# A change to a kernel

A Trainium2 kernel in raw Bass. Each change is traced through the code before it is run; then its result is given, and at the end why.

## The inputs

From the reference program:

~~~python
kernel_name = 'mk_seq_postln_d1_jaxref_r8_99d7b2'
~~~

The reference program's inputs, by name, type and shape:

~~~text
L0_attn_x: float32 [32, 256, 128]
L0_attn_qkv_w: float32 [384, 128]
L0_attn_qkv_b: float32 [384]
L0_attn_proj_w: float32 [128, 128]
L0_attn_proj_b: float32 [128]
L0_ffn_ln1_w: float32 [128]
L0_ffn_c_attn_w: float32 [128, 384]
L0_ffn_c_proj_w: float32 [128, 128]
L0_ffn_ln2_w: float32 [128]
L0_ffn_router_w: float32 [128, 8]
L0_ffn_w1: float32 [128, 2048]
L0_ffn_w2: float32 [2048, 128]
~~~

## The kernel

This version passes the check below. Parts that the changes do not touch are left out, as marked.

~~~python
import numpy as np
import concourse.bass as bass
from concourse import mybir
from contextlib import ExitStack
C = 128
SEQ, T = 32, 256
H, HD = 16, 8
E, F = 8, 256
P = 128
QUADS, J = 4, 4
PAIR = 2 * T
PAIRS = SEQ * T // PAIR
TILES = PAIR // P
NF = E * F // P
DATA = 3 * 32
ROWS = DATA + H
MSCALE = 64.0
# ... lines 18 to 20 left out
SCALE = HD ** -0.5
class Ring:
    def __init__(self, slots, base):
        self.slots, self.base, self.used = slots, base, 0
    def next(self):
# ... lines 26 to 31 stand in the diff
    def __call__(self, per, k):
        return self.i * per + (self.off * per + k + 1)
    def raw(self, per, k):
# ... lines 35 to 83 stand in the diff
    ALU, ACT, AX = mybir.AluOpType, mybir.ActivationFunctionType, mybir.AxisListType
    x_v = x.rearrange("(n t p) c -> n p t c", t=TILES, p=P)
    out_v = out.rearrange("(n t p) c -> n p t c", t=TILES, p=P)
    ctx = ExitStack()
    with ctx:
        def sb(name, shape, dt=f32):
            return ctx.enter_context(nc.sbuf_tensor(name, shape, dt))
        def sem(name):
            return ctx.enter_context(nc.semaphore(name))
        hid = sb("hid", [P, NF, PAIR])
# ... lines 94 to 102 left out
        projs = {"A": sb("proj_as", [P, C]), "B": sb("proj_bs", [P, C])}
# ... lines 104 to 106 left out
        lnw = {"B": sb("ln1s", [P, 1]), "M": sb("ln2s", [P, 1])}
# ... lines 108 to 111 left out
        epsc = sb("epsc", [P, TILES])
        halfc = sb("halfc", [P, TILES])
        order = sb("order", [P, TILES, E])
        L = {}
        for s in "AB":
            L[s] = dict(
# ... lines 118 to 125 left out
                u=sb(f"u{s}", [P, QUADS, T]),
                rec=sb(f"rec{s}", [P, 2, H]),
                o=sb(f"o{s}", [P, TILES, C]),
                scratch=nc.dram_tensor(f"scratch{s}", [2, 2, P, PAIR], f16, kind="Internal").ap(),
            )
            L[s]["ot"] = L[s]["o"][:, :, :].rearrange("p t c -> p (t c)")
# ... lines 132 to 138 stand in the diff
        x12 = sb("x12", [P, TILES, C])
        zm = sb("zm", [P, TILES, C])
        xsm = sb("xsm", [P, 2, PAIR], f16)
        tmp = sb("tmp", [P, 2, 4, C])
        part = sb("part", [P, 2, C])
        half = sb("half", [P, C])
# ... lines 145 to 147 left out
        mv = {k: sb(f"mv{k}", [P, TILES, 2]) for k in ("a", "b", "m", "o")}
        ve = {k: sb(f"ve{k}", [P, TILES]) for k in ("a", "b", "m", "o")}
        rstd = {k: sb(f"rstd{k}", [P, TILES]) for k in ("a", "b", "m", "o")}
        lg = sb("lg", [P, TILES, E])
# ... lines 152 to 161 left out
        gate = sb("gate", [P, TILES, E])
        d_ps = [ctx.enter_context(nc.psum_tensor(f"d_ps{i}", [P, 512], f32)) for i in range(2)]
        a_ps = [ctx.enter_context(nc.psum_tensor(f"a_ps{i}", [P, 1024], f32)) for i in range(2)]
        u_ps = {s: ctx.enter_context(nc.psum_tensor(f"u_ps{s}", [P, 2, T], f32)) for s in "AB"}
        loaded = sem("loaded")
        rows_set = sem("rows_set")
        wait_carried = sem("wait_carried")
        consts = sem("consts")
        zeroed = sem("zeroed")
        split_w = sem("split_w")
# ... lines 172 to 201 stand in the diff
        masked = csem("masked")
# ... lines 203 to 229 stand in the diff
            def end(self):
                for s, k in self.k.items():
# ... lines 232 to 240 stand in the diff
                if hi - lo == 1:
                    turn(lo)
# ... lines 243 to 250 stand in the diff
            for dst, src in ((wa_f, w_a), (bcol[:, :], b_cols), (wb_f, w_b),
                             (idf[:, :], ident), (ropes[:, :, :], rope), (bv[:, :], bv_row.partition_broadcast(P)),
                             (pb[:, :], pb_row.partition_broadcast(P)), (projs["A"][:, :], proj_a),
                             (masks[:, :], mask), (lnw["B"][:, :], ln1), (projs["B"][:, :], proj_b),
                             (lnw["M"][:, :], ln2), (rt_f, router), (w1_f, w1),
                             (w2s[:, :, :], w2)):
                sp.dma_start(dst, src).then_inc(loaded, 16)
# ... lines 258 to 274 stand in the diff
                    q_src, k_src = B["scratch"][0], B["scratch"][1]
                    for c, h in ((0, 0), (1, 0), (2, 1)):
                        sp.dma_start(B["qp"][32 * c:32 * c + 32, :, :],
                                     q_src[h].rearrange("(q r) n -> r q n", q=QUADS)).then_inc(Z["packed"], 16)
                    for c, h in ((0, 0), (1, 1), (2, 0)):
                        for j in range(J):
                            r = 32 * c + HD * j
                            sp.dma_start(B["kz"][r:r + HD, :, j, :],
# ... lines 283 to 305 stand in the diff
                pool.memset(order[:, :, e:e + 1], float(E - e))
            pool.memset(L["A"]["v"][:, :, :, :], 0.0).then_inc(consts, 1)
            pool.memset(L["B"]["v"][:, :, :, :], 0.0).then_inc(consts, 1)
            pool.wait_ge(consts, 4)
            for s in "AB":
# ... lines 311 to 336 stand in the diff
                    rsqrt("b")
                if (s, step) == ("M", "ln"):
                    rsqrt("m")
# ... lines 340 to 351 stand in the diff
                                       base=0, channel_multiplier=-1).then_inc(masked, 1)
# ... lines 353 to 359 stand in the diff
                    tm = tmp[:, n % 2]
                    pool.tensor_tensor(part[:, :, :], tm[:, 0:2, :], tm[:, 2:4, :], ALU.add).then_inc(pool_link["M"], 1)
                    pool.wait_ge(pool_link["M"], now.link("M"))
                    pool.tensor_tensor(half[:, :], part[:, 0, :], part[:, 1, :], ALU.add).then_inc(pool_link["M"], 1)
# ... lines 364 to 377 stand in the diff
                    slot, count = now.a.next()
                    n = 8 * b + u
                    act.wait_ge(a_full, count)
                    act.wait_ge(Z["pv_done"], t(16, n))
                    if s == "B" and u % 2:
# ... lines 383 to 396 stand in the diff
                    act.wait_ge(gate_done, t(1, 0))
                    act.activation(ed[:, :], diff[:, :], ACT.Exp).then_inc(ed_done, 1)
                if step == "up":
                    c, = args
# ... lines 401 to 415 stand in the diff
            pe.wait_ge(split_w, 8)
            def three(dst, wide, moving):
                for n, (a, b) in enumerate(((0, 0), (1, 0), (0, 1))):
                    last = pe.matmul(dst, wide(a), moving(b), start=n == 0, stop=n == 2)
                return last
            def turned(now, src):
                slot, count = now.d.next()
                pe.wait_ge(d_free, count)
# ... lines 424 to 431 stand in the diff
                        turned(now, xin)
                    else:
                        pe.wait_ge(z_done[s], t(1, 1))
# ... lines 435 to 441 stand in the diff
                        pe.wait_ge(d_free, count)
                        three(d_ps[slot][:, :], lambda a: w[:, a, g, :], lambda b: xs[:, b, :]).then_inc(d_full, 1)
                    slot, count = now.d.next()
                    pe.wait_ge(d_free, count)
# ... lines 446 to 448 left out
                    last.then_inc(d_full, 1)
                if step == "max":
                    b, q = args
                    B = L[s]
                    if b == 0 and q == 0:
                        pe.wait_ge(S[s]["packed"], t(PACKS, PACKS))
                    for qt in range(2):
# ... lines 456 to 464 left out
                        for h in range(2):
                            slot, count = now.d.next()
                            pe.wait_ge(d_free, count)
                            last = pe.matmul(d_ps[slot][:, :], wide, B["kz"][0:DATA, q, 2 * h:2 * h + 2, b * T:(b + 1) * T],
                                             start=True, stop=s == "A")
                            if s == "B":
                                last = pe.matmul(d_ps[slot][:, :].rearrange("p (j n) -> p j n", j=2)[:, :, P:T], big[:, :],
                                                 masks[:, :].unsqueeze(1).to_broadcast([P, 2, P]), start=False, stop=True)
# ... lines 473 to 479 stand in the diff
                        last = pe.transpose(d_ps[slot][0:H, qt * P:(qt + 1) * P], L[s]["mx"][:, b, qt, :], idf[:, :])
                    last.then_inc(d_full, 1)
                if step == "exp":
                    b, u = args
                    B = L[s]
                    q, kt = u // 2, u % 2
                    if u == 0:
                        pe.wait_ge(S[s]["mrows"][b], t(64, 64))
                    slot, count = now.a.next()
                    pe.wait_ge(a_free, count)
                    first = P if s == "B" and kt else 0
                    n = T - first
                    for j in range(J):
                        last = pe.matmul(a_ps[slot][:, j * n:(j + 1) * n], B["kz"][0:ROWS, q, j, b * T + kt * P:b * T + (kt + 1) * P],
                                         B["qp"][0:ROWS, q, b * T + first:(b + 1) * T], start=True, stop=True)
                    last.then_inc(a_full, 1)
                if step == "pv":
                    b, u = args
# ... lines 498 to 505 stand in the diff
                    for j in range(J):
                        last = pe.matmul(u_ps[s][32 * j:32 * j + 32, q % 2, first:T], B["v"][:, 2 * b + kt, J * q + j, :],
                                         B["pt"][:, u % 4, j, first:T], start=kt == 0, stop=kt == 1)
                    last.then_inc(Z["pv_done"], 1)
                if step == "ut":
                    b, qt = args
                    pe.wait_ge(S[s]["u_done"], t(4, 2 * b + 2))
                    slot, count = now.d.next()
                    pe.wait_ge(d_free, count)
                    for q in range(QUADS):
# ... lines 516 to 525 stand in the diff
                        last = pe.matmul(d_ps[slot][:, i * P:(i + 1) * P], L[s]["ot"][:, i * P:(i + 1) * P], projs[s][:, :],
# ... lines 527 to 533 stand in the diff
                        last = three(d_ps[slot][:, i * E:(i + 1) * E], lambda a: xsm[:, a, i * P:(i + 1) * P], lambda b: rts[:, b, :])
                    last.then_inc(d_full, 1)
                if step == "up":
                    c, = args
                    slot, count = now.a.next()
                    pe.wait_ge(a_free, count)
                    for k in range(2):
                        f = 2 * c + k
                        last = three(a_ps[slot][:, k * PAIR:(k + 1) * PAIR], lambda a: w1s[:, a, f * P:(f + 1) * P], lambda b: xsm[:, b, :])
                    last.then_inc(a_full, 1)
# ... lines 544 to 550 stand in the diff
                        for k in range(2):
                            f = 2 * (4 * g + e) + k
                            last = pe.matmul(d_ps[slot][:, e * C:(e + 1) * C], hid[:, f, tile * P:(tile + 1) * P], w2s[:, f, :],
                                             start=k == 0, stop=k == 1)
                    last.then_inc(d_full, 1)
            walk(pe, do)
        @block.vector
        def _(dve):
# ... lines 559 to 563 left out
            for f, hl in ((wa_f, lambda h: wa[:, h, :, :]), (wb_f, lambda h: wb[:, h, :, :]),
# ... lines 565 to 568 left out
                dve.tensor_tensor(hl(1), f, hl(0), ALU.subtract).then_inc(split_w, 1)
                k += 1
            dve.wait_ge(consts, 7)
            def ring(now):
# ... lines 573 to 586 stand in the diff
                    last.then_inc(stats_done[k], 1)
                def normalised(k, dst, src, done):
                    dve.wait_ge(rstd_done[k], t(1, 1))
                    for i in range(TILES):
                        last = dve.tensor_scalar(dst[:, i, :], src[:, i, :], mv[k][:, i, 0:1], rstd[k][:, i:i + 1], ALU.subtract, ALU.mult)
                    last.then_inc(done, 1)
# ... lines 593 to 631 stand in the diff
                    v = L[s]["v"]
                    for i in range(TILES):
                        src = ps[:, i * P:(i + 1) * P].rearrange("p (h d) -> p h d", d=HD)
                        if s == "A":
# ... lines 636 to 644 stand in the diff
                    for qt in range(2):
                        if s == "B" and qt == 0:
                            ps = ring(now)
                            dve.tensor_reduce(mx[:, b, 0, J * q:J * q + J], ps[:, :].rearrange("p (j n) -> p j n", j=J), AX.X, ALU.max).then_inc(d_free, 1)
                            continue
                        for h in range(2):
# ... lines 651 to 744 stand in the diff
                    tile, g = args
                    n = 2 * tile + g
# ... lines 747 to 755 stand in the diff
                    normalised("o", yout, acc, out_done)
            walk(dve, do, DVE_LINKS)
_INS = ["x", "w_a", "b_cols", "bv_row", "proj_a", "pb_row", "ln1", "w_b", "proj_b", "ln2", "router", "w1", "w2",
# ... lines 759 to 798 left out
    args = [nc.dram_tensor(f"in_{k}", arrays[k].shape, mybir.dt.from_np(arrays[k].dtype), kind="ExternalInput").ap() for k in _INS]
# ... lines 800 to 803 left out
~~~

## The check

Each version is built for the chip and then run in the instruction-level simulator with its race detector on. The run must end, and the outputs must be finite and agree with the reference within bounds. A version can fail by a data race, a semaphore race, a deadlock, NaN or inf, wrong values, a read of memory that it has not written, or a refusal by the build. The simulator fills memory that was never written with NaN and refuses most reads of bytes that still belong to an earlier tile. The race detector takes semaphore waits and drains, with what follows from them, as order. Queue order serves between TensorE's matmuls and transposes, except in the row-tile case below; on another engine it does not order a compute instruction's write after an earlier compute instruction's read, whatever the distance. It also counts as data races, when nothing orders them, two engines on one PSUM bank and 32-partition quadrant, reads included; two matmuls from different row tiles of one tiling mode into one bank and quadrant; and two Pool instructions in which different Q7 cores both read or both write the same 16 partitions, the cores being counted from each operand's start partition. A wait on an engine's compute instruction covers its earlier compute instructions. Most reads of SBUF or PSUM bytes last written under another tensor's name are refused, padding included.

## Change 1, to the kernel above

~~~diff
--- before.py
+++ after.py
@@ -26,6 +26,8 @@
         i = self.used
         self.used += 1
         return i % self.slots, self.base + (i + 1)
+    def freed(self, i):
+        return self.base + (i + 3)
 class Turn:
     def __init__(self, i, off):
         self.i, self.off = i, off
@@ -35,49 +37,63 @@
         return self.i * per + (self.off * per + k)
     def index(self):
         return self.i + self.off if self.off else self.i
-def stage_steps():
-    def attention(s):
-        steps = []
-        def maxima(b):
-            return [(s, "max", b, q) for q in range(QUADS)] + [(s, "mt", b)]
-        def weights(b):
-            out = []
-            for u in range(8):
-                out.append((s, "exp", b, u))
-                if u >= 2:
-                    out.append((s, "pv", b, u - 2))
-                if u == 6:
-                    out.append((s, "uev", b, 0))
-            return out + [(s, "pv", b, 6), (s, "pv", b, 7), (s, "uev", b, 1), (s, "ut", b, 0), (s, "ut", b, 1)]
-        steps += maxima(0)
-        steps += merge([weights(0), maxima(1)])
-        steps += weights(1)
-        return steps + [(s, "ot"), (s, "proj")]
-    a = [("A", "in"), ("A", "qkv"), ("A", "pack")] + attention("A") + [("A", "ln")]
-    b = [("B", "ln"), ("B", "in"), ("B", "qkv"), ("B", "pack")] + attention("B")
-    m = [("M", "ln"), ("M", "in"), ("M", "logits"), ("M", "route1"), ("M", "e2"), ("M", "route2")]
-    m += [("M", "up", c) for c in range(NF // 2)]
-    m += [("M", "down", t, g) for t in range(TILES) for g in range(2)]
-    m += [("M", "out")]
-    return {"A": a, "B": b, "M": m}
-def merge(lists):
+def merge(*lists):
     keyed = []
     for n, steps in enumerate(lists):
         keyed += [((k + 0.5) / len(steps), n, k, s) for k, s in enumerate(steps)]
     return [x[3] for x in sorted(keyed, key=lambda x: x[:3])]
-D_UNITS = {"A": 46, "B": 36, "M": 10}
-PACKS = 16 * (3 + 3 * J)
-A_UNITS = {"A": 16, "B": 16, "M": 8}
+def turn_steps():
+    def maxima(s, b):
+        return [(s, "max", b, q) for q in range(QUADS)] + [(s, "mt", b)]
+    def weights(s, b):
+        out = []
+        for u in range(8):
+            out.append((s, "exp", b, u))
+            if u >= 2:
+                out.append((s, "pv", b, u - 2))
+            if u == 6:
+                out.append((s, "uev", b, 0))
+        return out + [(s, "pv", b, 6), (s, "pv", b, 7), (s, "uev", b, 1), (s, "ut", b, 0), (s, "ut", b, 1)]
+    down = [("M", "down", t, g) for t in range(TILES) for g in range(2)]
+    route = [("M", k) for k in ("ln", "in", "logits", "route1", "e2", "route2")]
+    up = [("M", "up", c) for c in range(NF // 2)]
+    before_b = [("B", k) for k in ("ln", "in", "qkv", "pack")]
+    return (
+        merge(route + up, maxima("A", 0) + maxima("A", 1), before_b)
+        + merge(weights("A", 0) + weights("A", 1), maxima("B", 0) + merge(weights("B", 0), maxima("B", 1)), down[:5])
+        + merge([("A", "ot"), ("A", "proj"), ("A", "ln"), ("A0", "in"), ("A0", "qkv"), ("A0", "pack")],
+                weights("B", 1), down[5:] + [("M", "out")])
+        + [("B", "ot"), ("B", "proj")]
+    )
+SECTIONS = [
+    (0, 1, {"A0": 0}),
+    (1, 2, {"A0": 0, "A": -1}),
+    (2, 3, {"A0": 0, "A": -1, "B": -2}),
+    (3, PAIRS, {"A0": 0, "A": -1, "B": -2, "M": -3}),
+    (PAIRS, PAIRS + 1, {"A": -1, "B": -2, "M": -3}),
+    (PAIRS + 1, PAIRS + 2, {"B": -2, "M": -3}),
+    (PAIRS + 2, PAIRS + 3, {"M": -3}),
+]
+def d_units(s, step, *args):
+    if step == "max":
+        return 4 if s == "A" else 3
+    if step == "qkv":
+        return 5 if s == "A0" else 3
+    return int(step in ("in", "mt", "ut", "ot", "proj", "logits", "down"))
+def a_units(s, step, *args):
+    return int(step in ("exp", "up"))
 def sections():
-    stages = stage_steps()
     out = []
     for lo, hi, offs in SECTIONS:
-        lists = [stages[s] for s in "MBA" if s in offs]
-        out.append((lo, hi, offs, interleave(lists)))
+        steps = [x for x in turn_steps() if x[0] in offs]
+        d_at, a_at, nd, na = {}, {}, 0, 0
+        for x in steps:
+            d_at[x], a_at[x] = nd, na
+            nd, na = nd + d_units(*x), na + a_units(*x)
+        assert nd % 2 == 0 and na % 2 == 0
+        out.append((lo, hi, offs, steps, d_at, a_at, nd, na))
     return out
-SECTIONS = [(0, PAIRS, {"A": 0, "B": 0, "M": 0})]
-def interleave(lists):
-    return [x for l in lists[::-1] for x in l]
+PACKS = 16 * (3 + 3 * J)
 def program(nc, x, w_a, b_cols, bv_row, proj_a, pb_row, ln1, w_b, proj_b, ln2, router, w1, w2,
             ident, rope, mask, ones_rows, out):
     f32, f16 = mybir.dt.float32, mybir.dt.float16
@@ -132,7 +148,8 @@
         xin = sb("xin", [P, TILES, C])
         xpb = sb("xpb", [P, TILES, C])
         rot = sb("rot", [P, 4, PAIR])
-        ya = sb("ya", [P, TILES, C])
+        ya = xpb
+        x1r = sb("x1r", [P, TILES, C])
         x1 = sb("x1", [P, TILES, C])
         zb = sb("zb", [P, TILES, C])
         x2 = sb("x2", [P, TILES, C])
@@ -172,30 +189,22 @@
         d_full, d_free = sem("d_full"), sem("d_free")
         a_full, a_free = sem("a_full"), sem("a_free")
         counted = []
-        def csem(name):
-            counted.append(sem(name))
-            return counted[-1]
+        def csem(name, start=1):
+            counted.append((sem(name), start))
+            return counted[-1][0]
         x_loaded = csem("x_loaded")
         xpb_done = csem("xpb_done")
-        rot_done = csem("rot_done")
+        split_done = csem("split_done")
         out_stored = csem("out_stored")
         out_done = csem("out_done")
-        x1_done, x2_done = csem("x1_done"), csem("x2_done")
+        x1_done = csem("x1_done")
         S = {}
         for s in "AB":
-            S[s] = {k: csem(f"{k}_{s}") for k in (
-                "xs_done",
-                "split_done",
+            S[s] = {k: csem(f"{k}_{s}", 4 if k == "pv_done" else 1) for k in (
                 "stored",
                 "packed",
-                "v_done",
-                "mx_done",
-                "mt_done",
-                "exp_done",
                 "pv_done",
                 "u_done",
-                "o_done",
-                "ot_done",
             )}
             S[s]["mrows"] = [csem(f"mrows{b}_{s}") for b in range(2)]
         x12_done = csem("x12_done")
@@ -203,27 +212,29 @@
         z_done = {s: csem(f"z_done{s}") for s in "BM"}
         stats_done = {k: csem(f"stats_done_{k}") for k in ("a", "b", "m", "o")}
         rstd_done = {k: csem(f"rstd_done_{k}") for k in ("a", "b", "m", "o")}
-        xsm_done = csem("xsm_done")
         diff_done, ed_done, gate_done = csem("diff_done"), csem("ed_done"), csem("gate_done")
-        hid_done = csem("hid_done")
-        gated = csem("gated")
-        summed = csem("summed")
-        dve_link = {s: sem(f"dve_link_{s}") for s in "ABM"}
-        pool_link = {s: sem(f"pool_link_{s}") for s in "ABM"}
-        DVE_LINKS = {"A": 7, "B": 9, "M": 19}
-        POOL_LINKS = {"A": 5, "B": 1, "M": 18}
+        summed = csem("summed", 2)
+        dve_link = {s: sem(f"dve_link_{s}") for s in ("A0", "A", "B", "M")}
+        pool_link = {s: sem(f"pool_link_{s}") for s in ("A0", "A", "B", "M")}
+        DVE_LINKS = {"A0": 1, "A": 5, "B": 9, "M": 18}
+        POOL_LINKS = {"A0": 4, "A": 1, "B": 1, "M": 18}
         N_LOADS = 15
         plan = sections()
         class Now:
-            def __init__(self, i, lo, offs, base, links=None):
+            def __init__(self, i, section, base, links):
+                lo, _, offs, _, self.d_at, self.a_at, nd, na = section
                 self.turn = {s: Turn(i, o) for s, o in offs.items()}
-                nd = sum(D_UNITS[s] for s in offs)
-                na = sum(A_UNITS[s] for s in offs)
-                if isinstance(i, int):
-                    self.d, self.a = Ring(2, base[0]), Ring(2, base[1])
-                else:
-                    self.d, self.a = Ring(2, i * nd + (base[0] - lo * nd)), Ring(2, i * na + (base[1] - lo * na))
+                self.d = Ring(2, (i - lo) * nd + base[0] if isinstance(i, int) else i * nd + (base[0] - lo * nd))
+                self.a = Ring(2, (i - lo) * na + base[1] if isinstance(i, int) else i * na + (base[1] - lo * na))
                 self.per, self.k = links, {s: 0 for s in offs}
+            def d_done(self, *step, unit=0):
+                return self.d.freed(self.d_at[step] + unit)
+            def a_done(self, *step):
+                return self.a.freed(self.a_at[step])
+            def d_before(self):
+                return self.d.base + 2
+            def a_before(self):
+                return self.a.base + 2
             def link(self, s):
                 self.k[s] += 1
                 return self.turn[s].raw(self.per[s], self.k[s])
@@ -232,9 +243,10 @@
                     assert self.per is None or k == self.per[s], (s, k, self.per[s])
         def walk(eng, do, links=None):
             base = [0, 0]
-            for lo, hi, offs, steps in plan:
+            for section in plan:
+                lo, hi, _, steps, _, _, nd, na = section
                 def turn(i):
-                    now = Now(i, lo, offs, tuple(base), links)
+                    now = Now(i, section, tuple(base), links)
                     for step in steps:
                         do(now, *step)
                     now.end()
@@ -243,8 +255,8 @@
                 else:
                     with eng.Fori(lo, hi) as i:
                         turn(i)
-                base[0] += (hi - lo) * sum(D_UNITS[s] for s in offs)
-                base[1] += (hi - lo) * sum(A_UNITS[s] for s in offs)
+                base[0] += (hi - lo) * nd
+                base[1] += (hi - lo) * na
         block = ctx.enter_context(nc.Block())
         @block.sync
         def _(sp):
@@ -258,17 +270,22 @@
             sp.wait_ge(zeroed, 2)
             for s in "AB":
                 sp.dma_start(L[s]["kz"][DATA:ROWS, :, :, :], ones_rows).then_inc(rows_set, 16)
-            def do(now, s, step, *args):
-                t = now.turn[s]
-                if (s, step) == ("A", "in"):
-                    sp.wait_ge(S["A"]["xs_done"], t(1, 0))
+            def do(now, stage, step, *args):
+                t = now.turn[stage]
+                s = "A" if stage == "A0" else stage
+                if stage == "A0" and step == "in":
+                    sp.wait_ge(d_free, now.d_before())
                     sp.wait_ge(xpb_done, t(1, 0))
+                    sp.sem_inc(wait_carried, 1)
                     sp.dma_start(xin[:, :, :], x_v[t.index(), :, :, :]).then_inc(x_loaded, 16)
                 if step == "pack":
                     B, Z = L[s], S[s]
                     sp.wait_ge(Z["packed"], t(PACKS, 0))
                     for w in range(2):
-                        sp.wait_ge(Z["split_done"], t(2, w + 1))
+                        if s == "A":
+                            sp.wait_ge(split_done, t(2, w + 1))
+                        else:
+                            sp.wait_ge(d_free, now.d_done("B", "qkv", unit=w))
                         sp.dma_start(B["scratch"][w].rearrange("h p n -> p h n"), B["qs"][:, w, :, :]).then_inc(Z["stored"], 16)
                     sp.wait_ge(Z["pv_done"], t(16, 3))
                     sp.wait_ge(Z["stored"], t(32, 32))
@@ -283,23 +300,21 @@
                                          k_src[h].rearrange("(q j d) n -> j d q n", q=QUADS, j=J)[j]).then_inc(Z["packed"], 16)
                 if step == "mt":
                     b, = args
-                    sp.wait_ge(S[s]["mt_done"], t(2, b + 1))
+                    sp.wait_ge(d_free, now.d_done(s, "mt", b))
                     for q in range(QUADS):
                         sp.dma_start(L[s]["qp"][DATA:ROWS, q, b * T:(b + 1) * T], L[s]["mt"][:, b, :]).then_inc(S[s]["mrows"][b], 16)
                 if step == "out":
                     sp.wait_ge(out_done, t(1, 1))
+                    sp.sem_inc(wait_carried, 1)
                     sp.dma_start(out_v[t.index(), :, :, :], yout[:, :, :]).then_inc(out_stored, 16)
-            for q in counted[0::4]:
-                sp.sem_inc(q, 1)
+            for q, start in counted[0::4]:
+                sp.sem_inc(q, start)
             walk(sp, do)
             sp.wait_ge(out_stored, 1 + 16 * PAIRS)
         @block.gpsimd
         def _(pool):
-            for q in counted[1::4]:
-                pool.sem_inc(q, 1)
-            pool.sem_inc(summed, 1)
-            for s in "AB":
-                pool.sem_inc(S[s]["pv_done"], 3)
+            for q, start in counted[1::4]:
+                pool.sem_inc(q, start)
             pool.memset(epsc[:, :], EPS).then_inc(consts, 1)
             pool.memset(halfc[:, :], -0.5).then_inc(consts, 1)
             for e in range(E):
@@ -311,26 +326,27 @@
                 pool.memset(L[s]["v"][:, :, :, HD:HD + 1], 1.0).then_inc(consts, 1)
             pool.wait_ge(loaded, 16 * N_LOADS)
             pool.tensor_scalar(big[:, :], idf[:, :], DIAG, 0.0, ALU.mult, ALU.add).then_inc(consts, 1)
-            def do(now, s, step, *args):
-                t = now.turn[s]
+            def do(now, stage, step, *args):
+                t = now.turn[stage]
+                s = "A" if stage == "A0" else stage
                 def rsqrt(k, per_pair_credit=True):
                     pool.wait_ge(stats_done[k], t(1, 1))
-                    pool.tensor_tensor(ve[k][:, :], mv[k][:, :, 1], epsc[:, :], ALU.add).then_inc(pool_link[s], 1)
-                    pool.wait_ge(pool_link[s], now.link(s))
+                    pool.tensor_tensor(ve[k][:, :], mv[k][:, :, 1], epsc[:, :], ALU.add).then_inc(pool_link[stage], 1)
+                    pool.wait_ge(pool_link[stage], now.link(stage))
                     pool.tensor_tensor(rstd[k][:, :], ve[k][:, :], halfc[:, :], ALU.pow).then_inc(rstd_done[k], 1)
-                if (s, step) == ("A", "in"):
+                if stage == "A0" and step == "in":
                     pool.wait_ge(x_loaded, t(16, 16))
                     pool.wait_ge(x1_done, t(1, 0))
                     pool.tensor_tensor(xpb[:, :, :], xin[:, :, :], pb[:, :].unsqueeze(1).to_broadcast([P, TILES, C]), ALU.add).then_inc(xpb_done, 1)
-                if (s, step) == ("A", "qkv"):
+                if stage == "A0" and step == "qkv":
                     for w in range(2):
-                        pool.wait_ge(rot_done, t(4, 2 * w + 2))
+                        pool.wait_ge(d_free, now.d_done("A0", "qkv", unit=2 * w + 1))
                         pool.wait_ge(S["A"]["stored"], t(32, 0))
-                        pool.tensor_tensor(L["A"]["qs"][:, w, 0, :], rot[:, 2 * w, :], rot[:, 2 * w + 1, :], ALU.add).then_inc(pool_link["A"], 1)
-                        pool.wait_ge(pool_link["A"], now.link("A"))
-                        pool.tensor_tensor(rot[:, 2 * w, :], rot[:, 2 * w, :], rot[:, 2 * w + 1, :], ALU.add).then_inc(pool_link["A"], 1)
-                        pool.wait_ge(pool_link["A"], now.link("A"))
-                        pool.tensor_tensor(L["A"]["qs"][:, w, 1, :], rot[:, 2 * w, :], L["A"]["qs"][:, w, 0, :], ALU.subtract).then_inc(S["A"]["split_done"], 1)
+                        pool.tensor_tensor(L["A"]["qs"][:, w, 0, :], rot[:, 2 * w, :], rot[:, 2 * w + 1, :], ALU.add).then_inc(pool_link["A0"], 1)
+                        pool.wait_ge(pool_link["A0"], now.link("A0"))
+                        pool.tensor_tensor(rot[:, 2 * w, :], rot[:, 2 * w, :], rot[:, 2 * w + 1, :], ALU.add).then_inc(pool_link["A0"], 1)
+                        pool.wait_ge(pool_link["A0"], now.link("A0"))
+                        pool.tensor_tensor(L["A"]["qs"][:, w, 1, :], rot[:, 2 * w, :], L["A"]["qs"][:, w, 0, :], ALU.subtract).then_inc(split_done, 1)
                 if (s, step) == ("A", "ln"):
                     rsqrt("a")
                 if (s, step) == ("B", "ln"):
@@ -340,12 +356,12 @@
                 if (s, step) == ("M", "out"):
                     rsqrt("o")
                 if (s, step) == ("B", "proj"):
-                    pool.wait_ge(x2_done, t(1, 1))
-                    pool.tensor_tensor(x12[:, :, :], x2[:, :, :], x1[:, :, :], ALU.add).then_inc(x12_done, 1)
+                    pool.wait_ge(d_free, now.d_done("B", "proj"))
+                    pool.tensor_tensor(x12[:, :, :], x2[:, :, :], x1r[:, :, :], ALU.add).then_inc(x12_done, 1)
                 if (s, step) == ("B", "exp"):
                     b, u = args
                     kt = u % 2
-                    pool.wait_ge(S["B"]["exp_done"], t(16, 8 * b + u + 1))
+                    pool.wait_ge(a_free, now.a_done("B", "exp", b, u))
                     pool.sem_inc(wait_carried, 1)
                     v = L["B"]["pt"][:, u % 4, :, kt * P:(kt + 1) * P]
                     pool.affine_select(out=v, in_=v, pattern=[[0, J], [1, P]], compare_op=ALU.is_ge, fill=0.0,
@@ -353,7 +369,7 @@
                 if (s, step) == ("M", "down"):
                     tile, g = args
                     n = 2 * tile + g
-                    pool.wait_ge(gated, t(8, n + 1))
+                    pool.wait_ge(d_free, now.d_done("M", "down", tile, g))
                     if n == 0:
                         pool.wait_ge(out_done, t(1, 0))
                         pool.wait_ge(x12_done, t(1, 1))
@@ -364,14 +380,15 @@
                     pool.wait_ge(pool_link["M"], now.link("M"))
                     pool.tensor_tensor(acc[:, tile, :], half[:, :], x12[:, tile, :] if g == 0 else acc[:, tile, :], ALU.add).then_inc(summed, 1)
                     pool.wait_ge(summed, t(8, n + 2))
-            walk(pool, do, {"A": POOL_LINKS["A"], "B": POOL_LINKS["B"], "M": POOL_LINKS["M"]})
+            walk(pool, do, POOL_LINKS)
         @block.scalar
         def _(act):
-            for q in counted[2::4]:
-                act.sem_inc(q, 1)
+            for q, start in counted[2::4]:
+                act.sem_inc(q, start)
             act.sem_inc(a_free, 2)
-            def do(now, s, step, *args):
-                t = now.turn[s]
+            def do(now, stage, step, *args):
+                t = now.turn[stage]
+                s = "A" if stage == "A0" else stage
                 if step == "exp":
                     b, u = args
                     B, Z = L[s], S[s]
@@ -383,14 +400,12 @@
                         dst, src = B["pt"][:, u % 4, :, P:T], a_ps[slot][:, 0:J * P].rearrange("p (j n) -> p j n", j=J)
                     else:
                         dst, src = B["pt"][:, u % 4, :, :], a_ps[slot][:, :].rearrange("p (j n) -> p j n", j=J)
-                    act.activation(dst, src, ACT.Exp, scale=SCALE).then_inc(Z["exp_done"], 1)
-                    act.wait_ge(Z["exp_done"], t(16, n + 1))
-                    act.sem_inc(a_free, 1)
+                    act.activation(dst, src, ACT.Exp, scale=SCALE).then_inc(a_free, 1)
                 if step == "uev":
                     b, half_ = args
                     B, Z = L[s], S[s]
                     act.wait_ge(Z["pv_done"], t(16, 8 * b + 4 * half_ + 4 + 3))
-                    act.wait_ge(Z["o_done"], t(4, 2 * b))
+                    act.wait_ge(d_free, now.d_done(s, "ut", 0, 1) if b else now.d_before())
                     act.activation(B["u"][:, 2 * half_:2 * half_ + 2, :], u_ps[s][:, :, :], ACT.Copy).then_inc(Z["u_done"], 1)
                 if step == "e2":
                     act.wait_ge(diff_done, t(1, 1))
@@ -401,15 +416,13 @@
                     slot, count = now.a.next()
                     act.wait_ge(a_full, count)
                     if c == 0:
-                        act.wait_ge(gated, t(8, 0))
-                    act.activation(hid[:, 2 * c:2 * c + 2, :], a_ps[slot][:, :].rearrange("p (c n) -> p c n", c=2), ACT.Gelu).then_inc(hid_done, 1)
-                    act.wait_ge(hid_done, t(8, c + 1))
-                    act.sem_inc(a_free, 1)
+                        act.wait_ge(d_free, now.d_before())
+                    act.activation(hid[:, 2 * c:2 * c + 2, :], a_ps[slot][:, :].rearrange("p (c n) -> p c n", c=2), ACT.Gelu).then_inc(a_free, 1)
             walk(act, do)
         @block.tensor
         def _(pe):
-            for q in counted[3::4]:
-                pe.sem_inc(q, 1)
+            for q, start in counted[3::4]:
+                pe.sem_inc(q, start)
             pe.wait_ge(loaded, 16 * N_LOADS)
             pe.wait_ge(rows_set, 32)
             pe.wait_ge(consts, 7)
@@ -424,8 +437,9 @@
                 for i in range(TILES):
                     last = pe.transpose(d_ps[slot][:, i * P:(i + 1) * P], src[:, i, :], idf[:, :])
                 last.then_inc(d_full, 1)
-            def do(now, s, step, *args):
-                t = now.turn[s]
+            def do(now, stage, step, *args):
+                t = now.turn[stage]
+                s = "A" if stage == "A0" else stage
                 if step == "in":
                     if s == "A":
                         pe.wait_ge(x_loaded, t(16, 16))
@@ -435,7 +449,7 @@
                         turned(now, zb if s == "B" else zm)
                 if step == "qkv":
                     xs, w = L[s]["xs"], wa if s == "A" else wb
-                    pe.wait_ge(S[s]["xs_done"], t(1, 1))
+                    pe.wait_ge(d_free, now.d_done(stage, "in"))
                     n_t = 4 if s == "A" else 2
                     for g in range(n_t):
                         slot, count = now.d.next()
@@ -473,7 +487,7 @@
                             last.then_inc(d_full, 1)
                 if step == "mt":
                     b, = args
-                    pe.wait_ge(S[s]["mx_done"], t(2, b + 1))
+                    pe.wait_ge(d_free, now.d_done(s, "max", b, QUADS - 1, unit=3 if s == "A" else 2))
                     slot, count = now.d.next()
                     pe.wait_ge(d_free, count)
                     for qt in range(2):
@@ -498,8 +512,11 @@
                     B, Z = L[s], S[s]
                     q, kt = u // 2, u % 2
                     if b == 0 and u == 0:
-                        pe.wait_ge(Z["v_done"], t(1, 1))
-                    pe.wait_ge(masked if s == "B" else Z["exp_done"], t(16, 8 * b + u + 1))
+                        pe.wait_ge(d_free, now.d_before() if s == "A" else now.d_done("B", "qkv", unit=2))
+                    if s == "A":
+                        pe.wait_ge(a_free, now.a_done("A", "exp", b, u))
+                    else:
+                        pe.wait_ge(masked, t(16, 8 * b + u + 1))
                     if u % 4 == 0:
                         pe.wait_ge(Z["u_done"], t(4, 2 * b + u // 4))
                     first = P if s == "B" and kt else 0
@@ -516,10 +533,10 @@
                         last = pe.transpose(d_ps[slot][:, q * P:(q + 1) * P], L[s]["u"][:, q, qt * P:(qt + 1) * P], idf[:, :])
                     last.then_inc(d_full, 1)
                 if step == "ot":
-                    pe.wait_ge(S[s]["o_done"], t(4, 4))
+                    pe.wait_ge(d_free, now.d_done(s, "ut", 1, 1))
                     turned(now, L[s]["o"])
                 if step == "proj":
-                    pe.wait_ge(S[s]["ot_done"], t(1, 1))
+                    pe.wait_ge(d_free, now.d_done(s, "ot"))
                     slot, count = now.d.next()
                     pe.wait_ge(d_free, count)
                     for i in range(TILES):
@@ -527,7 +544,7 @@
                                          start=True, stop=True)
                     last.then_inc(d_full, 1)
                 if step == "logits":
-                    pe.wait_ge(xsm_done, t(1, 1))
+                    pe.wait_ge(d_free, now.d_done("M", "in"))
                     slot, count = now.d.next()
                     pe.wait_ge(d_free, count)
                     for i in range(TILES):
@@ -544,7 +561,7 @@
                 if step == "down":
                     tile, g = args
                     if g == 0:
-                        pe.wait_ge(hid_done, t(8, 8))
+                        pe.wait_ge(a_free, now.a_done("M", "up", NF // 2 - 1))
                     slot, count = now.d.next()
                     pe.wait_ge(d_free, count)
                     for e in range(4):
@@ -573,14 +590,15 @@
                 slot, count = now.d.next()
                 dve.wait_ge(d_full, count)
                 return d_ps[slot]
-            def do(now, s, step, *args):
-                t = now.turn[s]
-                link = dve_link[s]
+            def do(now, stage, step, *args):
+                t = now.turn[stage]
+                s = "A" if stage == "A0" else stage
+                link = dve_link[stage]
                 def stats_of(k, src):
                     for i in range(TILES):
                         last = dve.bn_stats(stats[k][:, i, :], src[:, i, :])
                     last.then_inc(link, 1)
-                    dve.wait_ge(link, now.link(s))
+                    dve.wait_ge(link, now.link(stage))
                     dve.sem_inc(wait_carried, 1)
                     for i in range(TILES):
                         last = dve.bn_aggr(mv[k][:, i, :], stats[k][:, i, :])
@@ -593,39 +611,31 @@
                 if step == "in":
                     xs = xsm if s == "M" else L[s]["xs"]
                     if s == "M":
-                        dve.wait_ge(hid_done, t(8, 0))
+                        dve.wait_ge(a_free, now.a_before())
                     ps = ring(now)
                     if s == "A":
                         dve.tensor_copy(xs[:, 0, :], ps[:, :]).then_inc(link, 1)
-                        dve.wait_ge(link, now.link(s))
-                        dve.tensor_tensor(xs[:, 1, :], ps[:, :], xs[:, 0, :], ALU.subtract).then_inc(S["A"]["xs_done"], 1)
-                        dve.wait_ge(S["A"]["xs_done"], t(1, 1))
+                        dve.wait_ge(link, now.link(stage))
+                        dve.tensor_tensor(xs[:, 1, :], ps[:, :], xs[:, 0, :], ALU.subtract).then_inc(d_free, 1)
                     else:
                         dve.tensor_scalar(xs[:, 0, :], ps[:, :], lnw[s][:, 0:1], None, ALU.mult).then_inc(link, 1)
-                        dve.wait_ge(link, now.link(s))
-                        done = xsm_done if s == "M" else S[s]["xs_done"]
-                        dve.scalar_tensor_tensor(xs[:, 1, :], ps[:, :], lnw[s][:, 0:1], xs[:, 0, :], ALU.mult, ALU.subtract).then_inc(done, 1)
-                        dve.wait_ge(done, t(1, 1))
-                    dve.sem_inc(d_free, 1)
-                if (s, step) == ("A", "qkv"):
-                    dve.wait_ge(S["A"]["split_done"], t(2, 0))
+                        dve.wait_ge(link, now.link(stage))
+                        dve.scalar_tensor_tensor(xs[:, 1, :], ps[:, :], lnw[s][:, 0:1], xs[:, 0, :], ALU.mult, ALU.subtract).then_inc(d_free, 1)
+                if stage == "A0" and step == "qkv":
+                    dve.wait_ge(split_done, t(2, 0))
                     for g in range(4):
                         ps = ring(now)
                         dve.scalar_tensor_tensor(rot[:, g, :].rearrange("p (b n) -> p b n", b=2), ps[:, :].rearrange("p (b n) -> p b n", b=2),
                                                  bcol[:, g:g + 1], ropes[:, g % 2, :].unsqueeze(1).to_broadcast([P, 2, T]),
-                                                 ALU.add, ALU.mult).then_inc(rot_done, 1)
-                        dve.wait_ge(rot_done, t(4, g + 1))
-                        dve.sem_inc(d_free, 1)
+                                                 ALU.add, ALU.mult).then_inc(d_free, 1)
                 if (s, step) == ("B", "qkv"):
                     dve.wait_ge(S["B"]["stored"], t(32, 0))
                     for g in range(2):
                         ps = ring(now)
                         qs = L["B"]["qs"]
                         dve.tensor_copy(qs[:, g, 0, :], ps[:, :]).then_inc(link, 1)
-                        dve.wait_ge(link, now.link(s))
-                        dve.tensor_tensor(qs[:, g, 1, :], ps[:, :], qs[:, g, 0, :], ALU.subtract).then_inc(S["B"]["split_done"], 1)
-                        dve.wait_ge(S["B"]["split_done"], t(2, g + 1))
-                        dve.sem_inc(d_free, 1)
+                        dve.wait_ge(link, now.link(stage))
+                        dve.tensor_tensor(qs[:, g, 1, :], ps[:, :], qs[:, g, 0, :], ALU.subtract).then_inc(d_free, 1)
                 if step == "qkv":
                     dve.wait_ge(S[s]["pv_done"], t(16, 3))
                     ps = ring(now)
@@ -636,9 +646,7 @@
                             last = dve.tensor_tensor(v[:, i, :, 0:HD], src, bv[:, :].rearrange("p (h d) -> p h d", d=HD), ALU.add)
                         else:
                             last = dve.tensor_copy(v[:, i, :, 0:HD], src)
-                    last.then_inc(S[s]["v_done"], 1)
-                    dve.wait_ge(S[s]["v_done"], t(1, 1))
-                    dve.sem_inc(d_free, 1)
+                    last.then_inc(d_free, 1)
                 if step == "max":
                     b, q = args
                     mx = L[s]["mx"]
@@ -651,94 +659,84 @@
                             ps = ring(now)
                             at = J * q + 2 * h
                             dve.tensor_reduce(mx[:, b, qt, at:at + 2], ps[:, :].rearrange("p (j n) -> p j n", j=2), AX.X, ALU.max).then_inc(d_free, 1)
-                    if q == QUADS - 1:
-                        dve.wait_ge(d_free, now.d.base + (now.d.used + 2))
-                        dve.sem_inc(S[s]["mx_done"], 1)
                 if step == "mt":
                     b, = args
                     for bb in range(2):
                         dve.wait_ge(S[s]["mrows"][bb], t(64, 0))
                     ps = ring(now)
-                    dve.tensor_scalar(L[s]["mt"][:, b, :], ps[0:H, 0:T], -1.0 / MSCALE, None, ALU.mult).then_inc(S[s]["mt_done"], 1)
-                    dve.wait_ge(S[s]["mt_done"], t(2, b + 1))
-                    dve.sem_inc(d_free, 1)
+                    dve.tensor_scalar(L[s]["mt"][:, b, :], ps[0:H, 0:T], -1.0 / MSCALE, None, ALU.mult).then_inc(d_free, 1)
                 if step == "ut":
                     b, qt = args
                     B = L[s]
                     ps = ring(now)
                     v = ps[:, :].rearrange("p (h r) -> p h r", r=32)
                     dve.reciprocal(B["rec"][:, qt, :], v[:, :, HD]).then_inc(link, 1)
-                    dve.wait_ge(link, now.link(s))
+                    dve.wait_ge(link, now.link(stage))
                     dve.tensor_tensor(B["o"][:, 2 * b + qt, :].rearrange("p (h d) -> p h d", d=HD), v[:, :, 0:HD],
-                                      B["rec"][:, qt, :].unsqueeze(2).to_broadcast([P, H, HD]), ALU.mult).then_inc(S[s]["o_done"], 1)
-                    dve.wait_ge(S[s]["o_done"], t(4, 2 * b + qt + 1))
-                    dve.sem_inc(d_free, 1)
+                                      B["rec"][:, qt, :].unsqueeze(2).to_broadcast([P, H, HD]), ALU.mult).then_inc(d_free, 1)
                 if step == "ot":
                     ps = ring(now)
-                    dve.tensor_copy(L[s]["ot"], ps[:, :]).then_inc(S[s]["ot_done"], 1)
-                    dve.wait_ge(S[s]["ot_done"], t(1, 1))
-                    dve.sem_inc(d_free, 1)
+                    dve.tensor_copy(L[s]["ot"], ps[:, :]).then_inc(d_free, 1)
                 if step == "proj":
                     if s == "A":
                         dve.wait_ge(xpb_done, t(1, 1))
                         dst, res = ya, xpb
                     else:
                         dve.wait_ge(x12_done, t(1, 0))
-                        dst, res = x2, x1
+                        dst, res = x2, x1r
                     ps = ring(now)
-                    dve.tensor_tensor(dst[:, :, :], ps[:, :].rearrange("p (t c) -> p t c", t=TILES), res[:, :, :], ALU.add).then_inc(link, 1)
-                    dve.wait_ge(link, now.link(s))
-                    dve.sem_inc(d_free, 1)
-                    if s == "B":
-                        dve.sem_inc(x2_done, 1)
+                    dve.tensor_tensor(dst[:, :, :], ps[:, :].rearrange("p (t c) -> p t c", t=TILES), res[:, :, :], ALU.add).then_inc(d_free, 1)
                 if (s, step) == ("A", "ln"):
+                    dve.wait_ge(d_free, now.d_done("A", "proj"))
                     stats_of("a", ya)
+                    normalised("a", x1, ya, x1_done)
+                if (s, step) == ("B", "ln"):
+                    dve.wait_ge(x1_done, t(1, 1))
+                    stats_of("b", x1)
                     dve.wait_ge(x12_done, t(1, 0))
-                    normalised("a", x1, ya, x1_done)
-                    dve.wait_ge(x1_done, t(1, 1))
-                if (s, step) == ("B", "ln"):
-                    stats_of("b", x1)
+                    dve.tensor_copy(x1r[:, :, :], x1[:, :, :]).then_inc(link, 1)
+                    dve.wait_ge(link, now.link(stage))
                     normalised("b", zb, x1, z_done["B"])
                 if (s, step) == ("M", "ln"):
+                    dve.wait_ge(d_free, now.d_before())
                     stats_of("m", x2)
                     dve.wait_ge(out_stored, t(16, 0))
                     normalised("m", zm, x2, z_done["M"])
                 if step == "logits":
                     ps = ring(now)
-                    dve.tensor_copy(lg[:, :, :], ps[:, 0:TILES * E].rearrange("p (t e) -> p t e", e=E)).then_inc(link, 1)
-                    dve.wait_ge(link, now.link(s))
-                    dve.sem_inc(d_free, 1)
+                    dve.tensor_copy(lg[:, :, :], ps[:, 0:TILES * E].rearrange("p (t e) -> p t e", e=E)).then_inc(d_free, 1)
                 def wide(ap):
                     return ap.unsqueeze(2).to_broadcast([P, TILES, E])
                 def choose(n, src):
                     dve.tensor_reduce(best[:, n, :], src, AX.X, ALU.max).then_inc(link, 1)
-                    dve.wait_ge(link, now.link(s))
+                    dve.wait_ge(link, now.link(stage))
                     dve.tensor_tensor(eq[:, :, :], src, wide(best[:, n, :]), ALU.is_ge).then_inc(link, 1)
-                    dve.wait_ge(link, now.link(s))
+                    dve.wait_ge(link, now.link(stage))
                     dve.tensor_tensor(eq[:, :, :], eq[:, :, :], order[:, :, :], ALU.mult).then_inc(link, 1)
-                    dve.wait_ge(link, now.link(s))
+                    dve.wait_ge(link, now.link(stage))
                     dve.tensor_reduce(turn_[:, :], eq[:, :, :], AX.X, ALU.max).then_inc(link, 1)
-                    dve.wait_ge(link, now.link(s))
+                    dve.wait_ge(link, now.link(stage))
                     dve.tensor_tensor(sel[:, n, :, :], eq[:, :, :], wide(turn_[:, :]), ALU.is_equal).then_inc(link, 1)
-                    dve.wait_ge(link, now.link(s))
+                    dve.wait_ge(link, now.link(stage))
                 if step == "route1":
+                    dve.wait_ge(d_free, now.d_done("M", "logits"))
                     choose(0, lg[:, :, :])
                     dve.scalar_tensor_tensor(rest[:, :, :], sel[:, 0, :, :], -3.0e38, lg[:, :, :], ALU.mult, ALU.add).then_inc(link, 1)
-                    dve.wait_ge(link, now.link(s))
+                    dve.wait_ge(link, now.link(stage))
                     choose(1, rest[:, :, :])
                     dve.tensor_tensor(diff[:, :], best[:, 1, :], best[:, 0, :], ALU.subtract).then_inc(diff_done, 1)
                 if step == "route2":
                     dve.wait_ge(ed_done, t(1, 1))
                     dve.tensor_scalar(den[:, :], ed[:, :], 1.0, None, ALU.add).then_inc(link, 1)
-                    dve.wait_ge(link, now.link(s))
+                    dve.wait_ge(link, now.link(stage))
                     dve.reciprocal(wts[:, 0, :], den[:, :]).then_inc(link, 1)
-                    dve.wait_ge(link, now.link(s))
+                    dve.wait_ge(link, now.link(stage))
                     dve.tensor_tensor(wts[:, 1, :], wts[:, 0, :], ed[:, :], ALU.mult).then_inc(link, 1)
-                    dve.wait_ge(link, now.link(s))
+                    dve.wait_ge(link, now.link(stage))
                     for n in range(2):
                         last = dve.tensor_tensor(gsel[:, n, :, :], sel[:, n, :, :], wide(wts[:, n, :]), ALU.mult)
                     last.then_inc(link, 1)
-                    dve.wait_ge(link, now.link(s))
+                    dve.wait_ge(link, now.link(stage))
                     dve.tensor_tensor(gate[:, :, :], gsel[:, 0, :, :], gsel[:, 1, :, :], ALU.add).then_inc(gate_done, 1)
                     dve.wait_ge(gate_done, t(1, 1))
                 if step == "down":
@@ -747,9 +745,7 @@
                     dve.wait_ge(summed, t(8, n))
                     ps = ring(now)
                     dve.tensor_tensor(tmp[:, n % 2], ps[:, :].rearrange("p (e c) -> p e c", e=4),
-                                      gate[:, tile, 4 * g:4 * g + 4].unsqueeze(2).to_broadcast([P, 4, C]), ALU.mult).then_inc(gated, 1)
-                    dve.wait_ge(gated, t(8, n + 1))
-                    dve.sem_inc(d_free, 1)
+                                      gate[:, tile, 4 * g:4 * g + 4].unsqueeze(2).to_broadcast([P, 4, C]), ALU.mult).then_inc(d_free, 1)
                 if (s, step) == ("M", "out"):
                     dve.wait_ge(summed, t(8, 8 + 1))
                     stats_of("o", acc)
~~~

### Trace

1. The diff, hunk by hunk.
   - `Ring.freed` is added.
   - The step lists become one merged `turn_steps()`, with `SECTIONS` skewing A0, A, B and M by 0, -1, -2 and -3; `d_at` and `a_at` number the ring units.
   - `ya` becomes `xpb`, and `x1r` is new.
   - Many counted semaphores go; `csem` takes a start value (4 for `pv_done`, 2 for `summed`).
   - Link counts change, and `Now` gains `d_done`, `a_done`, `d_before` and `a_before`.
   - SP, Pool, ACT, PE and DVE replace named waits by `d_free` and `a_free` counts, and DVE/ACT put the increment on the reading instruction.
   - B `ln` copies `x1` to `x1r`; `x12` is built from `x1r`.

2. Ring counts. `next` returns `base + (i + 1)`, `freed` returns `base + (i + 3)`. `act.sem_inc(a_free, 2)` gives a start of 2, so unit 0 freed is value 3, as `freed` says. The `d_free` start lies in left-out lines. D units are A0 1+5=6, A 32+2+4+1+1=40, B 1+3+24+2+4+2=36, M 10: the full turn has 92, and every section is even, so slot parity holds. A units are 16, 16 and 8. These counts agree.

3. Link counts. DVE: A0 `in` 1; A `ut` 4 + stats 1 = 5; B 1+2+4+1+1 = 9; M 1+1+11+4+1 = 18. Pool: A0 4, A 1, B 1, M 2+16 = 18. All match the tables.

4. Is `ya = xpb` safe? `proj` reads and writes the same elements after `xpb_done` t(1,1). Pool rewrites `xpb` only after `x1_done` t(1,0), the last read by `normalised("a", x1, ya, x1_done)`. Ordered.

5. `x1r` and `x1`. `x1r` is written in B `ln` after `x12_done` t(1,0), with `link` waited on; its readers are DVE `proj` and the Pool add, which waits for `d_done("B","proj")`. Is `x1` overwritten by A `ln` while B `ln` still reads it? `z_done["B"]` is awaited by PE in B `in`, whose `d_full` DVE awaits before A `ln` of that turn. Closed.

6. Removed self-waits on DVE. `rec[:, qt]`: the `link` wait of the next `ut` covers the previous multiply. `lg`: `d_done("M","logits")` precedes `choose`. `x2`: `d_before()` precedes `stats_of("m", x2)`. `hid`: ACT awaits `d_before()` at c=0. `xsm`: `a_before()`. `rot`: `split_done` t(2,0). Each has a replacement.

7. Start values. `pv_done` starts at 4, so `uev` half 0 at b=0 awaits 4·pair-count 4 plus start 4, that is t(16, 7) = 8 for the first pair: four `pv`. `summed` starts at 2, and `t(8, n+2)` = n+3 needs n+1 Pool adds. Fine.

8. Does the single order leave every wait pointing backwards? One wait points forwards. In `pv`: `if u % 4 == 0: pe.wait_ge(Z["u_done"], t(4, 2 * b + u // 4))`. At b=0, u=4 the value for the first pair is 2; `u_done` starts at 1, so one `uev` of this pair must have completed. In `weights` at u=6 the list appends `exp 6`, then `pv 4`, then `uev 0`. So `pv 4` on PE precedes in the list the ACT step it needs. This is harmless only when ACT has nothing between them that needs a later PE step.

9. Positions in `weights`: exp0 0, exp1 1, exp2 2, pv0 3, exp3 4, pv1 5, exp4 6, pv2 7, exp5 8, pv3 9, exp6 10, pv4 11, uev0 12, up to ut at 19; 20 entries. The second section part merges `weights("A",0)+weights("A",1)` (40 entries), a B list of 5 + 25 = 30, and `down[:5]`.

10. A's gap: b=0 keys 11.5/40 = 0.2875 and 12.5/40 = 0.3125. B keys 8.5/30 = 0.2833 and 9.5/30 = 0.3167 fall outside. b=1: 0.7875 to 0.8125; B's 23.5/30 = 0.7833 and 24.5/30 = 0.8167 fall outside. A's pairs stay free of B steps.

11. B's gap. In the inner merge, pv4 has key 11.5/20 = 0.575 and uev0 0.625; maxima at 0.1, 0.3, 0.5 come before both, so they take inner places 14 and 15, outer places 19 and 20. Keys: 19.5/30 = 0.65 and 20.5/30 = 0.6833. A's entry 26 has key 26.5/40 = 0.6625, between them. Entry 26 is entry 6 of `weights("A",1)`: `("A","exp",1,4)`.

12. Following it. The order is `("B","pv",0,4)`, `("A","exp",1,4)`, `("B","uev",0,0)`.
   - PE stops at `u_done` of B, value 2, and has not issued the A `exp` matmuls.
   - ACT, in its order, is at A `exp(1,4)`: `act.wait_ge(a_full, count)`, a count only those matmuls reach.
   - `uev(B,0,0)`, the only source of the missing `u_done`, stands after that wait on ACT.
   The Trainium skill's architecture page says each engine has its own instruction stream and synchronizes only through semaphores; nothing lets either stream skip its wait. Could a spare `a_full` count satisfy ACT? The count is that unit's own number, and PE increments once per unit in list order. No.

13. When? Section (2,3) is the first with both A and B; filtering by stage keeps order. Turns 0 and 1 hold no B steps. Part 3 has ACT steps from B alone, so it does not matter there.

14. Weighing. Steps 2 to 7 show buffers and counts in order, with no race or bad value found. The circular wait in step 12 holds on every schedule, in turn 2, before any output is stored. The forecast is a hang between the tensor and scalar streams.

Verdict before the run: it deadlocks (chance of passing: 4 in 100).

### Result

The version deadlocked.

~~~text
DeadlockException: Deadlock detected!
simulate(): machine quiescent with 43 timeline(s) still parked — deadlock:
  core 0 I-1297: parked on SemWait { wait: SyncWait { sync_type: semaphore, id: 108, ant_name: Some("a_full"), wait_mode: sem_ge_imm, wait_value: Some(36), wait_reg: None }, receive_overhead_ns: 4 }
  core 0 I-179: parked on SemWait { wait: SyncWait { sync_type: semaphore, id: 107, ant_name: Some("d_free"), wait_mode: sem_ge_imm, wait_value: Some(120), wait_reg: None }, receive_overhead_ns: 0 }
  core 0 I-2619: parked on SemWait { wait: SyncWait { sync_type: semaphore, id: 125, ant_name: Some("u_done_B"), wait_mode: sem_ge_imm, wait_value: Some(2), wait_reg: None }, receive_overhead_ns: 29 }
  core 0 I-517: parked on SemWait { wait: SyncWait { sync_type: semaphore, id: 109, ant_name: Some("a_free"), wait_mode: sem_ge_imm, wait_value: Some(40), wait_reg: None }, receive_overhead_ns: 8 }
[cut]
~~~

## Trying a fix

Steps 8 to 12 found this fault. `u_done_B` wait 2 is `pv` (0, 4) on PE; `a_full` wait 36 is 16 + 19 + 1, the unit of `("A","exp",1,4)` on ACT. `weights` must list `uev` 0 ahead of `pv` 4, so no merge separates them wrongly.

~~~diff
--- before.py
+++ after.py
@@ -50,8 +50,8 @@
         for u in range(8):
             out.append((s, "exp", b, u))
+            if u == 6:
+                out.append((s, "uev", b, 0))
             if u >= 2:
                 out.append((s, "pv", b, u - 2))
-            if u == 6:
-                out.append((s, "uev", b, 0))
         return out + [(s, "pv", b, 6), (s, "pv", b, 7), (s, "uev", b, 1), (s, "ut", b, 0), (s, "ut", b, 1)]
     down = [("M", "down", t, g) for t in range(TILES) for g in range(2)]
~~~

`uev` 0 needs only `pv` 0 to 3, which stand earlier, and `pv` 4 then waits on a step already listed. The other printed waits also point backwards in the merged order, so no circle remains. Neither step's wait value changes, and every list keeps its length, so ring parity and link counts hold. The risk is a race or wrong value that turn 2 hid, or something in the left-out lines; the printed buffer orderings look covered. Chance of passing: 86 in 100.

The patched version passed the check.

The run confirms that no deadlock, race or wrong value remains in the simulator; the patched version was not run on a chip. The patch cures the fault and adds no wait: `pv` 4 already waited for `uev` 0. One phrase of the forecast is false: "`uev` 0 needs only `pv` 0 to 3". It also waits for a `d_free` count, whose units belong to earlier turns (b=0) or are listed earlier (b=1).

## Why change 1 failed

Each stream runs its steps in list order, so a wait on a step later in the list holds only while nothing in between closes a circle. The rule comes from the code. Before the change whole stages were concatenated, and only maxima, which use no ACT step, were merged in. A chip would hang too (not run): the Trainium skill's page on debugging hangs lists an unsatisfiable set of semaphore waits as a cause.

The trace in hindsight. The forecast of a deadlock was right, and steps 11 and 12 decided it.

Step 7's phrase "4·pair-count 4 plus start 4" is garbled, but its value 8 recounts correctly. Step 10's test covers B keys; an M `down` key, 1.5/5 = 0.3, also lies in A's first gap, but ACT has no `down` step.

Step 2 left the `d_free` start open because its lines are left out; the finding does not rest on it. The patched version keeps the buffer and count changes of steps 2 to 7, and its pass supports their closings in the simulator.

To carry over. When step lists of several stages are merged into one order, check each wait whose producing step stands later in the list: any step that lands in that gap on the producer's engine, and needs, directly or through other engines, a step that the waiting engine issues only after that wait, closes a cycle.
